# A change to a kernel

A Trainium2 kernel in raw Bass. Each change is traced through the code before it is run; then its result is given, and at the end why.

## The inputs

From the reference program:

~~~python
kernel_name = 'mk_conv_seq_d1_conv_nchw512_1da565'
_drawn_inputs = setup_inputs
def setup_inputs(seed: int = 0):
    np.random.seed(seed)
    _w = jnp.asarray
    def _rec_inputs():
        import jax
        import jax.numpy as jnp
        _gk = jax.random.key(seed)
        x = 7.22e-05 + 1 * jax.random.normal(jax.random.fold_in(_gk, 1), (16, 512, 32, 32), jnp.float32)
        return x
    x = _rec_inputs()
    def _L0_conv_setup():
        import jax, jax.numpy as jnp
        import numpy as np
        NUM_HEADS = 8
        NUM_GROUPS = 32
        EPS = 1e-05
        def group_norm(x, w, b):
            B, C, H, W = x.shape
            xg = x.reshape(B, NUM_GROUPS, -1)
            mean = xg.mean(axis=-1, keepdims=True)
            var = xg.var(axis=-1, keepdims=True)
            xg = (xg - mean) * jax.lax.rsqrt(var + EPS)
            return xg.reshape(B, C, H, W) * w[None, :, None, None] + b[None, :, None, None]
        key = jax.random.key(seed)
        ks = jax.random.split(key, 3)
        B, C, H, W = (16, 512, 32, 32)
        x = jax.random.normal(ks[0], (B, C, H, W), dtype=jnp.float32)
        norm_w = jnp.ones((C,), jnp.float32)
        norm_b = jnp.zeros((C,), jnp.float32)
        qkv_w = jax.random.normal(ks[1], (3 * C, C), dtype=jnp.float32) * C ** (-0.5)
        qkv_b = jnp.zeros((3 * C,), jnp.float32)
        proj_w = jax.random.normal(ks[2], (C, C), dtype=jnp.float32) * C ** (-0.5)
        proj_b = jnp.zeros((C,), jnp.float32)
        return {'x': x, 'norm_w': norm_w, 'norm_b': norm_b, 'qkv_w': qkv_w, 'qkv_b': qkv_b, 'proj_w': proj_w, 'proj_b': proj_b}
    _L0_conv_all = _L0_conv_setup()
    _L0_conv_in = {k: v for k, v in _L0_conv_all.items() if k in ('norm_w', 'norm_b', 'qkv_w', 'qkv_b', 'proj_w', 'proj_b', )}
    del _L0_conv_all
    return {
        "x": x,
        "L0_conv_norm_w": _L0_conv_in["norm_w"],
        "L0_conv_norm_b": _L0_conv_in["norm_b"],
        "L0_conv_qkv_w": _L0_conv_in["qkv_w"],
        "L0_conv_qkv_b": _L0_conv_in["qkv_b"],
        "L0_conv_proj_w": _L0_conv_in["proj_w"],
        "L0_conv_proj_b": _L0_conv_in["proj_b"],
    }
def setup_inputs(seed=0):
    import zlib
    import numpy as np
    out = dict(_drawn_inputs(seed))
    spreads = {'L0_conv_norm_w': (1.0, 0.2),
     'L0_conv_norm_b': (0.0, 0.1),
     'L0_conv_qkv_b': (0.0, 0.1),
     'L0_conv_proj_b': (0.0, 0.1)}
    factors = {}
    for name, (base, spread) in spreads.items():
        noise = np.random.default_rng([zlib.crc32(name.encode()), seed]).standard_normal(out[name].shape)
        drawn = base * np.exp(spread * noise) if base else spread * noise
        out[name] = jnp.asarray(drawn.astype(out[name].dtype))
    for name, factor in factors.items():
        out[name] = (out[name] * factor).astype(out[name].dtype)
    return out
~~~

## The kernel

This version passes the check below. Parts that the changes do not touch are left out, as marked.

~~~python
from contextlib import ExitStack
from dataclasses import dataclass
import numpy as np
import concourse.bass as bass
from concourse import mybir
ALU = mybir.AluOpType
ACT = mybir.ActivationFunctionType
AX_X = mybir.AxisListType.X
F32 = mybir.dt.float32
F16 = mybir.dt.float16
P = 128
GROUPS = 32
# ... lines 13 to 15 left out
STRIDE = 8
# ... lines 17 to 19 left out
class Step:
    loop: object
    k: int
    def __add__(self, n):
        return Step(self.loop, self.k + n)
    def __sub__(self, n):
        return Step(self.loop, self.k - n)
    def of_image(self):
        return Step(self.loop, self.k - self.k % 4)
    def at(self, a, b=0):
        return a * self.k + b if self.loop is None else self.loop * (STRIDE * a) + (a * self.k + b)
def build_attention_block(nc, x, norm_w, norm_b, qkv_w, qkv_b, proj_w, proj_b, ident_in, group_in, out):
    B, C, H, W = x.shape
    L = H * W
    HEADS = 8
    D = C // HEADS
    CT = C // P
    LT = L // P
    PAIRS = HEADS // 2
    T = B * PAIRS
    HALF = L // 2
    QT = HALF // P
    SLOTS = LT
    ROWS = 3 * C + C
    RT = ROWS // P
    AHEAD = CT + 2
    SCALE = float(D) ** -0.5
    assert D == 64 and HALF == 512 and CT == 4 and LT == 8 and PAIRS == CT and T % 2 == 0
    PERIODS = 4
    ROW = 32
    K0, K1, Q0, Q1, V0, V1, O0, O1 = range(8)
    FIRST = ((0, K0), (0, Q0), (0, K1), (0, Q1), (0, V0), (0, V1), (1, K0))
    RANK = {K0: 1, Q0: 2, K1: 3, Q1: 4}
    MAXES_AHEAD = 10
    x_tiles = x.rearrange("b (t p) h w -> (b t) p (h w)", p=P)
    out_tiles = out.rearrange("b (t p) h w -> (b t) p (h w)", p=P)
    value_rows = nc.dram_tensor("value_rows", [2, C], F32, kind="Internal").ap()
    neg_rows = nc.dram_tensor("neg_rows", [4, HALF], F32, kind="Internal").ap()
    inverse_sums = nc.dram_tensor("inverse_sums", [4, HALF], F32, kind="Internal").ap()
    with ExitStack() as ctx:
        def sb(name, shape, dt=F32):
            return ctx.enter_context(nc.sbuf_tensor(name, shape, dt))
        def sem(name):
            return ctx.enter_context(nc.semaphore(name))
# ... lines 64 to 67 left out
        h_hi = sb("h_hi", [P, 2 * CT, L], F16)
        h_lo = sb("h_lo", [P, 2 * CT, L], F16)
        o_hi = sb("o_hi", [P, 2 * PAIRS, L], F16)
        o_lo = sb("o_lo", [P, 2 * PAIRS, L], F16)
# ... lines 72 to 82 left out
        prob = [prob_all[:, i] for i in range(SLOTS)]
        key_sums_all = sb("key_sums_all", [P, 4, 2, HALF])
        key_sums = [[key_sums_all[:, 2 * par + i] for i in range(2)] for par in range(2)]
        z_rows = sb("z_rows", [P, HALF])
        z_cols = sb("z_cols", [P, 4, QT])
        z_inv = sb("z_inv", [P, 4, QT])
        denom = [sb(f"denom{i}", [P, HALF]) for i in range(2)]
        o_raw = [[sb(f"o_raw{par}{i}", [P, HALF]) for i in range(2)] for par in range(2)]
        ident = sb("ident", [P, P])
        group_mean = sb("group_mean", [P, P])
        ones = sb("ones", [P, 32])
# ... lines 94 to 101 left out
        bias = sb("bias", [P, RT])
        row_max = sb("row_max", [P, RT])
        row_scale = sb("row_scale", [P, RT])
# ... lines 105 to 110 left out
        g_mean = sb("g_mean", [P, AHEAD])
        dev = sb("dev", [P, AHEAD])
        dev2 = sb("dev2", [P, AHEAD])
        spread = sb("spread", [P, AHEAD])
        var_eps = sb("var_eps", [P, AHEAD])
        rstd = sb("rstd", [P, AHEAD])
# ... lines 117 to 128 stand in the diff
            return row_homes[t // 8][:, (t % 8) * C : (t % 8 + 4) * C].rearrange("p (t c) -> p t c", c=C)
        def x_home(m):
            home = (o_hi, o_lo)[m // CT][:, 2 * (m % CT) : 2 * (m % CT) + 2, :]
            return home.rearrange("p a l -> p (a l)").bitcast(F32)
        rows = key_sums_all[:, 0:2].rearrange("p i h l -> p (i h l)").rearrange("p (r c) -> p r c", r=4)
        NORM_W, NORM_B, V_BIAS, V_SCALE = range(4)
        tiles = [ctx.enter_context(nc.psum_tensor(f"tile{i}", [P, 2, HALF], F32)) for i in range(3)]
        pv = ctx.enter_context(nc.psum_tensor("pv", [P, HALF], F32))
        side = ctx.enter_context(nc.psum_tensor("side", [P, HALF], F32))
        turns = (side[:], pv[:])
# ... lines 139 to 162 left out
        s_qkhi = sem("s_qkhi")
        s_qklo = sem("s_qklo")
        s_vnew = sem("s_vnew")
# ... lines 166 to 168 left out
        s_out = sems("s_out")
# ... lines 170 to 172 left out
        s_pool = sem("s_pool")
        s_max = sem("s_max")
        s_maxed = sem("s_maxed")
# ... lines 176 to 178 left out
        s_sub = sem("s_sub")
        s_nbias = sem("s_nbias")
        s_z = sem("s_z")
        s_zrow = sem("s_zrow")
        s_zcols = sem("s_zcols")
        s_zinv = sem("s_zinv")
        s_zdram = sem("s_zdram")
        s_denom = sem("s_denom")
# ... lines 187 to 200 stand in the diff
                one(Step(None, k), before=k > 0, proj=k >= PAIRS)
            rounds = (T - AHEAD - PAIRS - 1) // STRIDE
# ... lines 203 to 211 stand in the diff
            ahead = t.loop is not None or k < T - 2
            proj = k >= PAIRS
            return [(t + 1, Q0) if qkv else None, (t + 1, V0) if qkv else None,
                    (t + 1, K1) if qkv else None, (t + 1, V1) if qkv else None,
                    (t + 1, Q1) if qkv else None, (t - PAIRS, O0) if proj else None,
                    (t + 2, K0) if ahead else None, (t - PAIRS, O1) if proj else None]
# ... lines 218 to 221 left out
        def side_before(t, b):
            groups = (side_groups(t - 1) if t.loop is not None or t.k > 0 else [(Step(None, 1), K0)]) + side_groups(t)[:b]
            return [g for g in groups if g][-1]
        def side_number(t, b):
            if t.loop is not None:
                return t.at(8, len(FIRST) - 2 * PAIRS + b)
# ... lines 228 to 237 stand in the diff
                sp.wait_ge(semaphore, value)
                sp.sem_inc(s_passed["sp"], 1)
            sp.dma_start(rows[:, NORM_W, :], norm_w.rearrange("(a c) -> a c", a=1).to_broadcast([P, C])).then_inc(s_setup_in, 16)
            sp.dma_start(rows[:, NORM_B, :], norm_b.rearrange("(a c) -> a c", a=1).to_broadcast([P, C])).then_inc(s_setup_in, 16)
            with nc.allow_non_contiguous_dma(reason="biases, once"):
                sp.dma_start(bias_in[:, 0 : RT - CT], qkv_b.rearrange("(t p) -> p t", p=P)).then_inc(s_setup_in, 16)
                sp.dma_start(bias_in[:, RT - CT : RT], proj_b.rearrange("(t p) -> p t", p=P)).then_inc(s_setup_in, 16)
            sp.dma_start(ident[:], ident_in).then_inc(s_setup_in, 16)
            sp.dma_start(group_mean[:], group_in).then_inc(s_setup_in, 16)
            for m in range(AHEAD):
                sp.dma_start(x_home(m), x_tiles[m, :, :]).then_inc(s_xn, 16)
            qkv_rows = qkv_w.rearrange("(t p) c -> p t c", p=P)
            for part in (2, 0, 1):
                sp.dma_start(w_rows(CT * part), qkv_rows[:, CT * part : CT * (part + 1), :]).then_inc(s_w_in[part], 16)
            sp.dma_start(w_rows(3 * CT), proj_w.rearrange("(t p) c -> p t c", p=P)).then_inc(s_w_in[3], 16)
            sp.wait_ge(s_vscale, 1)
            with nc.allow_non_contiguous_dma(reason="scales and biases, once"):
                sp.dma_start(value_rows[0, :].rearrange("(t p) -> p t", p=P), row_scale[:, 2 * CT : 3 * CT]).then_inc(s_vscale_out, 16)
                sp.dma_start(value_rows[1, :].rearrange("(t p) -> p t", p=P), bias[:, 2 * CT : 3 * CT]).then_inc(s_vscale_out, 16)
# ... lines 257 to 261 left out
            def spread_maxima(t, qh):
                wait_passed(s_mboth, t.at(2, qh + 1))
                rows_of = neg_rows[2 * qh : 2 * qh + 2, :]
                sp.dma_start(rows_of.rearrange("h (p j) -> p h j", j=QT), neg_both[qh][:]).then_inc(s_mdram[qh], 16)
                wait_passed(s_mdram[qh], t.at(16, 32))
                for h in range(2):
                    sp.dma_start(shift[qh][:, h, :], neg_rows[2 * qh + h : 2 * qh + h + 1, :].to_broadcast([P, HALF])).then_inc(s_shift[qh], 16)
            def sum_columns(t):
                wait_passed(s_zrow, t.at(1, 1))
                for row in range(4):
                    sp.dma_start(z_cols[:, row, :], z_rows[ROW * row : ROW * row + 1, :]).then_inc(s_zcols, 16)
            def denominators(t):
                wait_passed(s_zinv, t.at(1, 1))
                wait_passed(s_denom, t.at(64, 64))
                sp.dma_start(inverse_sums.rearrange("h (p j) -> p h j", j=QT), z_inv[:]).then_inc(s_zdram, 16)
                wait_passed(s_omul, t.at(2, 2))
                wait_passed(s_zdram, t.at(16, 32))
                for row in range(4):
                    qh, h = divmod(row, 2)
                    sp.dma_start(denom[qh][D * h : D * h + D, :], inverse_sums[row : row + 1, :].to_broadcast([D, HALF])).then_inc(s_denom, 16)
            def load_residual(o):
                wait_passed(s_y, o.at(2, 2))
                for qh in range(2):
                    sp.dma_start(x_res[qh][:], x_tiles[ds(o.at(1), 1), :, qh * HALF : (qh + 1) * HALF].rearrange("a p l -> p (a l)")).then_inc(s_res[qh], 16)
            def store(o, qh):
                wait_passed(s_y, o.at(2, 2 + qh + 1))
                sp.dma_start(out_tiles[ds(o.at(1), 1), :, qh * HALF : (qh + 1) * HALF].rearrange("a p l -> p (a l)"), y_tile[qh][:]).then_inc(s_out[qh], 16)
            spread_maxima(Step(None, 0), 0)
            def pair(t, par, before, qkv, ahead, norm, proj):
                if norm:
                    wait_passed(s_hlo, t.at(1, AHEAD))
# ... lines 293 to 297 left out
                if before:
                    denominators(t - 1)
                spread_maxima(t, 1)
                if proj:
                    load_residual(t - PAIRS)
                if qkv:
# ... lines 304 to 327 stand in the diff
        def _(pe):
            pe.wait_ge(s_setup_in, 16 * 6)
            def group_product(m, n=1):
                pe.wait_ge(s_stats, m.at(1, n))
                pe.matmul(tiles[2][:, 0, 0:n], group_mean[:], mean_var[:, 0:n, 0], start=True, stop=True).then_inc(s_gmean, n)
            def group_spread(m, n=1):
                pe.wait_ge(s_spread, m.at(1, n))
                pe.matmul(tiles[2][:, 0, 8 : 8 + n], group_mean[:], spread[:, 0:n], start=True, stop=True).then_inc(s_gvar, n)
            group_product(Step(None, 0), AHEAD)
            group_spread(Step(None, 0), AHEAD)
            pe.wait_ge(s_vareps, AHEAD)
            for t in range(RT):
                pe.wait_ge(s_wrow, t + 1)
                if t >= 2:
                    pe.wait_ge(s_wlo, t - 1)
                for c in range(CT):
# ... lines 344 to 352 stand in the diff
                    mm = pe.matmul(bank, w_lo[:, c, w0 : w0 + P], r_hi, start=False, stop=(c == CT - 1))
                return mm
            def value_products(of, slot, vh, bank):
                for lt in range(4 * vh, 4 * vh + 4):
                    dst = bank[:, (lt % 4) * P : (lt % 4 + 1) * P]
                    for c in range(CT):
# ... lines 359 to 362 left out
                        mm = pe.matmul(dst, hl, wh, start=False, stop=(c == CT - 1))
                return mm
            def side_read(target, group):
                if group in (V0, V1):
                    pe.wait_ge(s_vnew, target.at(2, group - V0 + 1))
                elif group in (O0, O1):
                    pe.wait_ge(s_yproj, target.at(2, group - O0 + 1))
                else:
                    pe.wait_ge(s_qklo, target.at(4, RANK[group]))
            def side_product(target, group, bank=side[:]):
                slot = CT * (target.k // CT % 2)
                of = target.k % CT
                if group in (V0, V1):
                    mm = value_products(of, slot, group - V0, bank)
                elif group in (O0, O1):
                    mm = projection_products(3 * C + P * of, o_hi, o_lo, slot, group - O0, bank)
                elif group in (K0, K1):
                    mm = projection_products(C + P * of, h_hi, h_lo, slot, group - K0, bank)
                else:
                    mm = projection_products(P * of, h_hi, h_lo, slot, group - Q0, bank)
                mm.then_inc(s_side_full, 1)
            def max_tile(par, qh, i, bank):
                j, kh = divmod(i, 2)
                for h in range(2):
                    r = slice(D * h, D * h + D)
                    mm = pe.matmul(bank[:, h, :], q_hi[par][r, qh * HALF + j : (qh + 1) * HALF : QT],
                                   k_hi[par][r, kh * HALF : (kh + 1) * HALF], start=True, stop=True)
                mm.then_inc(s_max, 1)
            def maximum(t, par, p, m, qkv):
# ... lines 392 to 409 left out
            def last_of_tile_2(t, p, qkv):
                if MAXES_AHEAD - LT + 4 * p + 2 < 8 or qkv:
                    pe.wait_ge(s_maxed, t.at(2 * LT, MAXES_AHEAD + 4 * p + 3))
                else:
                    pe.wait_ge(s_sub, t.at(2 * LT, 4 * p + 4))
            def scores(t, par, u, bank):
# ... lines 416 to 425 left out
                for h, r in enumerate(half_rows):
                    mm = pe.matmul(bank[:, h, :], k_lo[par][r, keys], q_hi[par][r, cols], start=False, stop=True)
                mm.then_inc(s_full, 1)
            def values(t, par, u):
                qh, kt = divmod(u, LT)
                if u == 0:
                    pe.wait_ge(s_vnew, t.at(2, 2))
                if kt == 0:
                    pe.wait_ge(s_oraw, t.at(2, qh + 1))
                pe.wait_ge(s_exp, t.at(2 * LT, u + 3))
                for h in range(2):
# ... lines 437 to 447 stand in the diff
                if use >= 2:
                    side_read(Step(None, FIRST[use - 2][0]), FIRST[use - 2][1])
                side_product(Step(None, target), group, turns[use % 2])
            pe.wait_ge(s_qkhi, 4)
            for n in range(MAXES_AHEAD):
                if n >= 3:
                    pe.wait_ge(s_maxed, n - 2)
                max_tile(0, n // 8, n % 8, tiles[n % 3])
            def side_of(t, k):
                if side_groups(t)[k]:
                    target, group = side_groups(t)[k]
                    if group in (Q0, K0):
                        pe.wait_ge(s_hlo, target.of_image().at(1, CT))
                    if group == O0:
                        pe.wait_ge(s_olo, t.of_image().at(2, 2))
                    side_read(*side_before(t, k))
                    side_product(target, group)
# ... lines 465 to 471 stand in the diff
                        pe.wait_ge(s_maxed, t.at(2 * LT, MAXES_AHEAD - 1))
                    else:
                        last_of_tile_2(t, p - 1, qkv)
                    if p == 1 and before:
                        pe.wait_ge(s_zrow, t.at(1))
                    if p == 2 and norm:
                        pe.wait_ge(s_spread, (t + AHEAD).at(1, 1))
# ... lines 479 to 484 stand in the diff
                    scores(t, par, u + 2, tiles[1])
                    maximum(t, par, p, 2, qkv)
                    for back in (4, 3, 2, 1):
                        if p > 0:
                            values(t, par, u - back)
                        elif before:
                            values(t - 1, 1 - par, 2 * LT - back)
                    maximum(t, par, p, 3, qkv)
                    pe.wait_ge(s_sub, t.at(2 * LT, u + 5))
# ... lines 494 to 500 stand in the diff
                    if p == 2 and norm:
# ... lines 502 to 575 stand in the diff
            act.sem_inc(s_oraw, 1)
            def normed_high(m, x_tile):
                act.wait_ge(s_xnorm, m.at(1, 1))
                act.sem_inc(s_passed["act"], 1)
                act.activation(h_hi[:, m.k % (2 * CT), :], x_tile, ACT.Copy).then_inc(s_hhi, 1)
            for m in range(AHEAD):
                normed_high(Step(None, m), x_home(m))
            for t in range(RT):
                act.wait_ge(s_wt, t + 1)
                act.activation(w_hi[:, :, t * P : (t + 1) * P], tiles[1 + t % 2][:, 0, :].rearrange("p (c r) -> p c r", c=CT),
                               ACT.Copy).then_inc(s_whi, 1)
            def side_out(use, target, group, bank=side[:]):
                par = target.k % 2
                act.wait_ge(s_side_full, use + 1)
                if group in (V0, V1):
                    vh = group - V0
                    act.activation(v[par][:, 4 * vh : 4 * vh + 4, :].rearrange("p t d -> p (t d)"), bank, ACT.Copy).then_inc(s_vnew, 1)
# ... lines 593 to 604 left out
            def projected(use, o, qh, bank=side[:]):
                r = 3 * CT + o.k % CT
                act.wait_ge(s_side_full, use + 1)
                act.wait_ge(s_out[qh], o.at(16, 16))
                act.activation(y_tile[qh][:], bank, ACT.Identity, bias=bias[:, r : r + 1], scale=row_scale[:, r : r + 1]).then_inc(s_yproj, 1)
            def exponentials(t, u):
                act.wait_ge(s_sub, t.at(2 * LT, u + 3))
                act.activation(prob[u % SLOTS], prob[u % SLOTS], ACT.Exp, bias=exp_bias[:, 0:1], scale=SCALE).then_inc(s_exp, 1)
            def spreads(m):
                act.wait_ge(s_gmean, m.at(1, 1))
                act.activation(neg_mean[:], tiles[2][:, 0, 0:1], ACT.Copy, scale=-1.0).then_inc(s_dve, 1)
                act.activation(dev[:, 0:1], tiles[2][:, 0, 0:1], ACT.Identity, bias=mean_var[:, 0, 0:1], scale=-1.0).then_inc(s_dve, 2)
                act.wait_ge(s_dve, m.at(3, 3))
                act.activation(spread[:, 0:1], dev[:, 0:1], ACT.Identity, bias=mean_var[:, 0, 1:2], scale=dev[:, 0:1]).then_inc(s_spread, 1)
            def variance(m):
                act.wait_ge(s_gvar, m.at(1, 1))
                act.activation(var_eps[:, 0:1], tiles[2][:, 0, 8:9], ACT.Identity, bias=eps[:, 0:1]).then_inc(s_vareps, 1)
            def normalise(m, x_tile):
                act.wait_ge(s_rstd, m.at(1, 1))
                act.activation(norm_bias[:], neg_mean[:], ACT.Copy, scale=rstd[:, 0:1]).then_inc(s_nbias, 1)
                act.wait_ge(s_nbias, m.at(1, 1 - AHEAD))
                act.activation(x_tile, x_tile, ACT.Identity, bias=norm_bias[:, 0:1], scale=rstd[:, 0:1]).then_inc(s_xnorm, 1)
            def output(t, qh):
                act.wait_ge(s_pv, t.at(2 * LT, SLOTS + LT * (qh + 1)))
# ... lines 629 to 638 stand in the diff
            for use, (target, group) in enumerate(FIRST):
                side_out(use, Step(None, target), group, turns[use % 2])
            def side_evacuated(t, k):
                if side_groups(t)[k]:
                    target, group = side_groups(t)[k]
                    if group >= O0:
                        projected(side_number(t, k), target, group - O0)
                    else:
                        side_out(side_number(t, k), target, group)
            def pair(t, par, before, qkv, ahead, norm, proj):
                for p in range(PERIODS):
                    if p == 2 and before:
                        output_high(t - 1, 0)
                        output_high(t - 1, 1)
                    exponentials(t, 4 * p)
                    side_evacuated(t, 2 * p)
                    exponentials(t, 4 * p + 1)
# ... lines 656 to 662 stand in the diff
                        output(t, 0)
                    if p == 2 and norm:
                        variance(t + AHEAD)
                    if p == 3 and norm:
                        normalise(t + AHEAD, x_norm[:])
# ... lines 668 to 695 stand in the diff
            def link(ins):
                chain[0] += 1
                ins.then_inc(s_setup_v, 1)
                dve.wait_ge(s_setup_v, chain[0])
            dve.sem_inc(s_y, 2)
            link(dve.memset(ones[:], 1.0))
# ... lines 702 to 706 left out
            dve.sem_inc(s_sub, 2)
            dve.wait_ge(s_setup_in, 16 * 6)
            def statistics(m, x_tiles_in):
                n = len(x_tiles_in)
                dve.wait_ge(s_xn, m.at(16, 16 * n))
                for i, x_tile in enumerate(x_tiles_in):
                    for half in range(2):
                        dve.bn_stats(stats[:, i, half, :], x_tile[:, half * HALF : (half + 1) * HALF]).then_inc(s_bn, 1)
# ... lines 715 to 790 left out
            def side_low(target, group, bank=side[:]):
                par = target.k % 2
# ... lines 793 to 802 left out
            def reduce_max(n, qh, i, bank):
                j, kh = divmod(i, 2)
                dve.wait_ge(s_max, n + 1)
                dve.tensor_reduce(neg_max[qh][:, :, j, kh], bank[:], AX_X, ALU.max, negate=True).then_inc(s_maxed, 1)
            def max_columns(t, qh):
                dve.wait_ge(s_maxed, t.at(16, 8 * qh + 8))
                dve.wait_ge(s_mdram[qh], t.at(16, 16))
                dve.tensor_reduce(neg_both[qh][:], neg_max[qh][:], AX_X, ALU.min).then_inc(s_mboth, 1)
            def shifted(t, u, bank):
                qh, kt = divmod(u, LT)
                if kt == 0:
                    dve.wait_ge(s_shift[qh], t.at(32, 32))
                dve.wait_ge(s_full, t.at(2 * LT, u + 1))
                dve.wait_ge(s_pv, t.at(2 * LT, u + 1))
                dve.wait_ge(s_pool, t.at(14, 7 * qh + max(kt, 1)))
                dve.tensor_tensor(prob[u % SLOTS], bank[:], shift[qh][:], ALU.add).then_inc(s_sub, 1)
            def inverses(t):
                dve.wait_ge(s_zcols, t.at(64, 128))
                dve.wait_ge(s_zdram, t.at(16, 16))
                dve.reciprocal(z_inv[:], z_cols[:]).then_inc(s_zinv, 1)
# ... lines 823 to 830 left out
            def maximum(t, p, m, qkv):
                step = MAXES_AHEAD - LT + 4 * p + m
                if step < 8 or qkv:
                    reduce_max(t.at(2 * LT, MAXES_AHEAD + 4 * p + m), 0 if 8 <= step < 16 else 1, step % 8, tiles[2 if m == 2 else 0])
                if step == 7:
                    max_columns(t, 1)
                if step == 15 and qkv:
                    max_columns(t + 1, 0)
# ... lines 839 to 849 stand in the diff
                    shifted(t, u + 2, tiles[1])
                    maximum(t, p, 2, qkv)
                    maximum(t, p, 3, qkv)
# ... lines 853 to 892 stand in the diff
            pool.sem_inc(s_pool, 7)
            pool.sem_inc(s_z, 2)
            pool.sem_inc(s_omul, 2)
            pool.sem_inc(s_zcols, 64)
            pool.sem_inc(s_zdram, 16)
            pool.sem_inc(s_denom, 64)
            pool.sem_inc(s_olo, 2)
            for i in range(2):
                pool.sem_inc(s_out[i], 16)
# ... lines 902 to 904 left out
            def normed_low(m, x_tile):
                pool.wait_ge(s_hhi, m.at(1, 1))
                hi, lo = (h[:, m.k % (2 * CT), :] for h in (h_hi, h_lo))
                pool.tensor_tensor(lo, x_tile, hi, ALU.subtract).then_inc(s_hlo, 1)
# ... lines 909 to 912 left out
            def add_keys(t, u):
                qh, kt = divmod(u, LT)
                if kt == 0:
                    return
                acc = key_sums[t.k % 2][qh]
                pool.wait_ge(s_exp, t.at(2 * LT, u + 3))
                if kt == 1:
                    pool.wait_ge(s_z, t.at(1, 1))
                    pool.tensor_tensor(acc, prob[u % SLOTS - 1], prob[u % SLOTS], ALU.add).then_inc(s_pool, 1)
                else:
                    pool.wait_ge(s_pool, t.at(14, 7 * qh + 7 + kt - 1))
                    pool.tensor_tensor(acc, acc, prob[u % SLOTS], ALU.add).then_inc(s_pool, 1)
            def add_residual(o, qh):
                pool.wait_ge(s_yproj, o.at(2, qh + 1))
                pool.wait_ge(s_res[qh], o.at(16, 16))
                pool.tensor_tensor(y_tile[qh][:], y_tile[qh][:], x_res[qh][:], ALU.add).then_inc(s_y, 1)
            def divide(t, qh):
                out = o_raw[t.k % 2][qh]
                pool.wait_ge(s_denom, t.at(64, 128))
                pool.wait_ge(s_oraw, t.at(2, qh + 2))
                pool.tensor_tensor(out[:], out[:], denom[qh][:], ALU.mult).then_inc(s_omul, 1)
            def output_low(t, qh):
                pool.wait_ge(s_ohi, t.at(2, qh + 1))
                lo, hi = (o[:, t.k % (2 * PAIRS), qh * HALF : (qh + 1) * HALF] for o in (o_lo, o_hi))
                pool.tensor_tensor(lo, o_raw[t.k % 2][qh][:], hi, ALU.subtract).then_inc(s_olo, 1)
            def pair(t, par, before, qkv, ahead, norm, proj):
                for p in range(PERIODS):
# ... lines 940 to 945 left out
                    for u in range(4 * p, 4 * p + 4):
                        add_keys(t, u)
                        if u == 5 and before:
                            divide(t - 1, 0)
                            divide(t - 1, 1)
                        if u == 8 and before:
                            output_low(t - 1, 0)
# ... lines 953 to 965 stand in the diff
    import concourse.bacc as _bacc
    from concourse import mybir as _mybir
    from concourse.bass_utils import run_bass_kernel_spmd as _run
    nc = _bacc.Bacc("TRN2", target_bir_lowering=False, num_devices=1)
    arrays, args = {}, []
# ... lines 971 to 983 left out
~~~

## The check

Each version is built for the chip and then run in the instruction-level simulator with its race detector on. The run must end, and the outputs must be finite and agree with the reference within bounds. A version can fail by a data race, a semaphore race, a deadlock, NaN or inf, wrong values, a read of memory that it has not written, or a refusal by the build. The simulator fills memory that was never written with NaN and refuses most reads of bytes that still belong to an earlier tile. The race detector takes semaphore waits and drains, with what follows from them, as order. Queue order serves between TensorE's matmuls and transposes, except in the row-tile case below; on another engine it does not order a compute instruction's write after an earlier compute instruction's read, whatever the distance. It also counts as data races, when nothing orders them, two engines on one PSUM bank and 32-partition quadrant, reads included; two matmuls from different row tiles of one tiling mode into one bank and quadrant; and two Pool instructions in which different Q7 cores both read or both write the same 16 partitions, the cores being counted from each operand's start partition. A wait on an engine's compute instruction covers its earlier compute instructions. Most reads of SBUF or PSUM bytes last written under another tensor's name are refused, padding included.

## Change 1, to the kernel above

~~~diff
--- before.py
+++ after.py
@@ -117,12 +117,6 @@
         minus_half = sb("minus_half", [P, AHEAD])
         row_homes = (prob_all[:, 0 : SLOTS // 2].rearrange("p a b l -> p (a b l)"),
                      prob_all[:, SLOTS // 2 :].rearrange("p a b l -> p (a b l)"))
-        def halves_of(home, c):
-            return home[:].rearrange("p a l -> p (a l)").bitcast(F32)[:, c * L : (c + 1) * L]
-        def last_x(c):
-            return halves_of(h_hi, c)
-        def last_y(c, qh):
-            return halves_of(h_lo, c)[:, qh * HALF : (qh + 1) * HALF]
         def w_row(t):
             return row_homes[t // 8][:, (t % 8) * C : (t % 8 + 1) * C]
         def w_rows(t):
@@ -187,14 +181,10 @@
         s_oraw = sem("s_oraw")
         s_omul = sem("s_omul")
         s_ohi = sem("s_ohi")
-        s_xlast = sem("s_xlast")
-        s_xbias = sem("s_xbias")
-        s_last = sem("s_last")
-        s_ylast = sem("s_ylast")
         s_olo = sem("s_olo")
         s_passed = {name: sem(f"s_passed_{name}") for name in ("sp", "act", "dve")}
         block = ctx.enter_context(nc.Block())
-        def steps(eng, pair, finish):
+        def steps(eng, pair, flush):
             def one(t, before=True, qkv=True, ahead=True, norm=True, proj=True):
                 pair(t, t.k % 2, before=before, qkv=qkv, ahead=ahead, norm=norm, proj=proj)
             for k in range(PAIRS + 1):
@@ -203,9 +193,9 @@
             with eng.Fori(0, rounds) as i:
                 for k in range(STRIDE):
                     one(Step(i, PAIRS + 1 + k))
-            for k in range(PAIRS + 1 + rounds * STRIDE, T - 1):
-                one(Step(None, k), ahead=k < T - 2, norm=k < T - AHEAD)
-            finish()
+            for k in range(PAIRS + 1 + rounds * STRIDE, T):
+                one(Step(None, k), qkv=k < T - 1, ahead=k < T - 2, norm=k < T - AHEAD)
+            flush()
         def side_groups(t):
             k = t.k if t.loop is None else PAIRS
             qkv = t.loop is not None or k < T - 1
@@ -228,10 +218,6 @@
             return len(FIRST) + sum(g is not None for k in range(t.k) for g in side_groups(Step(None, k))) + sum(
                 g is not None for g in side_groups(t)[:b])
         ALL_USES = len(FIRST) + 6 * T - 7 + 2 * (T - PAIRS)
-        LAST = Step(None, T - 1)
-        LAST_GROUPS = [(c, qh) for qh in range(2) for c in range(CT)]
-        last_banks = {(0, 0): tiles[1][:, 0, :], (1, 0): tiles[1][:, 1, :], (2, 0): tiles[2][:, 0, :], (3, 0): tiles[2][:, 1, :],
-                      (0, 1): tiles[0][:, 1, :], (1, 1): side[:], (2, 1): tiles[0][:, 0, :], (3, 1): pv[:]}
         @block.sync
         def _(sp):
             def wait_passed(semaphore, value):
@@ -304,24 +290,16 @@
                     spread_maxima(t + 1, 0)
                 if proj:
                     store(t - PAIRS, 0)
-            def finish():
-                store(LAST - 1 - PAIRS, 1)
-                spread_maxima(LAST, 1)
-                sum_columns(LAST - 1)
-                denominators(LAST - 1)
-                load_residual(LAST - PAIRS)
-                sp.wait_ge(s_vnew, 2 * T)
-                sp.wait_ge(s_qkhi, 4 * T)
-                for c in range(CT):
-                    sp.dma_start(last_x(c), x_tiles[T - PAIRS + c, :, :]).then_inc(s_xlast, 16)
-                for qh in range(2):
-                    store(LAST - PAIRS, qh)
-                sum_columns(LAST)
-                denominators(LAST)
-                for i, (c, qh) in enumerate(LAST_GROUPS):
-                    sp.wait_ge(s_ylast, i + 1)
-                    sp.dma_start(out_tiles[T - PAIRS + c, :, qh * HALF : (qh + 1) * HALF], last_y(c, qh)).then_inc(s_out[qh], 16)
-            steps(sp, pair, finish)
+            def flush():
+                last = Step(None, T - 1)
+                sum_columns(last)
+                store(last - PAIRS, 1)
+                denominators(last)
+                for k in range(T - PAIRS, T):
+                    load_residual(Step(None, k))
+                    for qh in range(2):
+                        store(Step(None, k), qh)
+            steps(sp, pair, flush)
             for i in range(2):
                 sp.wait_ge(s_out[i], 16 + 16 * T)
         @block.tensor
@@ -344,9 +322,9 @@
                     mm = pe.transpose(tiles[1 + t % 2][:, 0, c * P : (c + 1) * P], w_row(t)[:, c * P : (c + 1) * P], ident[:])
                 mm.then_inc(s_wt, 1)
             pe.wait_ge(s_wlo, RT)
-            def projection_products(w0, rhs_hi, rhs_lo, slot, half, bank, parts=range(CT)):
+            def projection_products(w0, rhs_hi, rhs_lo, slot, half, bank):
                 cols = slice(half * HALF, (half + 1) * HALF)
-                for c in parts:
+                for c in range(CT):
                     r_hi, r_lo = (r[:, slot + c, cols] for r in (rhs_hi, rhs_lo))
                     pe.matmul(bank, w_hi[:, c, w0 : w0 + P], r_hi, start=(c == 0), stop=False)
                     pe.matmul(bank, w_hi[:, c, w0 : w0 + P], r_lo, start=False, stop=False)
@@ -437,11 +415,11 @@
                     mm = pe.matmul(pv[D * h : D * h + D, :], v[par][:, kt, D * h : D * h + D], prob[u % SLOTS][:, h, :],
                                    start=(kt == 0), stop=(kt == LT - 1))
                 mm.then_inc(s_pv, 1)
-            def key_totals(t, par, bank):
+            def key_totals(t, par):
                 pe.wait_ge(s_pool, t.at(14, 21))
                 for row in range(4):
                     qh, h = divmod(row, 2)
-                    mm = pe.matmul(bank[ROW * row : ROW * row + ROW, 0, :], ones[:], key_sums[par][qh][:, h, :], start=True, stop=True)
+                    mm = pe.matmul(tiles[2][ROW * row : ROW * row + ROW, 0, :], ones[:], key_sums[par][qh][:, h, :], start=True, stop=True)
                 mm.then_inc(s_z, 1)
             pe.wait_ge(s_hlo, CT)
             for use, (target, group) in enumerate(FIRST):
@@ -465,7 +443,8 @@
             def pair(t, par, before, qkv, ahead, norm, proj):
                 for p in range(PERIODS):
                     u = 4 * p
-                    maximum(t, par, p, 0, qkv)
+                    if p == 0:
+                        pe.wait_ge(s_maxed, t.at(2 * LT, MAXES_AHEAD - 2))
                     pe.wait_ge(s_sub, t.at(2 * LT, u + 2))
                     scores(t, par, u, tiles[1])
                     if p == 0:
@@ -479,6 +458,7 @@
                     if p == 3 and norm:
                         pe.wait_ge(s_vareps, (t + AHEAD).at(1, 1))
                     scores(t, par, u + 1, tiles[2])
+                    maximum(t, par, p, 0, qkv)
                     side_of(t, 2 * p)
                     maximum(t, par, p, 1, qkv)
                     pe.wait_ge(s_sub, t.at(2 * LT, u + 3))
@@ -494,7 +474,7 @@
                     scores(t, par, u + 3, tiles[1])
                     if p == 0 and before:
                         last_of_tile_2(t, p, qkv)
-                        key_totals(t - 1, 1 - par, tiles[2])
+                        key_totals(t - 1, 1 - par)
                     if p == 1 and norm:
                         last_of_tile_2(t, p, qkv)
                         group_product(t + AHEAD)
@@ -502,74 +482,20 @@
                         last_of_tile_2(t, p, qkv)
                         group_spread(t + AHEAD)
                     side_of(t, 2 * p + 1)
-            def last_totals():
-                pe.wait_ge(s_zrow, T - 1)
-                pe.wait_ge(s_pool, 7 + 14 * (T - 1) + 11)
-                sums = key_sums[1]
-                def rows_of(qh, h):
-                    return tiles[0][ROW * (2 * qh + h) : ROW * (2 * qh + h + 1), 0, :]
-                for h in range(2):
-                    pe.matmul(rows_of(0, h), ones[:], sums[0][:, h, :], start=True, stop=True)
-                for h in range(2):
-                    pe.matmul(rows_of(1, h), ones[:], sums[1][:, h, :], start=True, stop=False)
-                for u in range(13, 16):
-                    for h in range(2):
-                        mm = pe.matmul(rows_of(1, h), ones[:], prob[u % SLOTS][:, h, :], start=False, stop=(u == 15))
-                mm.then_inc(s_z, 1)
-            def last_products(c, qh, parts):
-                slot = CT * ((T - 1) // CT % 2)
-                return projection_products(3 * C + P * c, o_hi, o_lo, slot, qh, last_banks[c, qh], parts)
-            def finish():
-                first = 2 * LT * (T - 1)
-                for e in range(6):
-                    if e == 0:
-                        pe.wait_ge(s_maxed, first + MAXES_AHEAD)
-                        pe.wait_ge(s_sub, first + 2)
-                    if e >= 3:
-                        pe.wait_ge(s_maxed, first + MAXES_AHEAD + e - 2)
-                    max_tile(1, 1, 2 + e, tiles[e % 3])
-                    if e == 2:
-                        for u in range(2 * LT - 4, 2 * LT):
-                            values(LAST - 1, 0, u)
-                side_of(LAST, 5)
-                pe.wait_ge(s_maxed, first + 2 * LT - 2)
-                key_totals(LAST - 1, 0, tiles[0])
-                for b in range(LT):
-                    for e in range(2):
-                        if b == 0:
-                            pe.wait_ge(s_maxed, first + 2 * LT - 1 + e)
-                        else:
-                            pe.wait_ge(s_sub, first + 2 * b + e + 1)
-                        scores(LAST, 1, 2 * b + e, tiles[1 + e])
-                    if b == 0:
-                        side_of(LAST, 7)
-                    else:
-                        values(LAST, 1, 2 * b - 2)
-                        values(LAST, 1, 2 * b - 1)
-                values(LAST, 1, 2 * LT - 2)
-                values(LAST, 1, 2 * LT - 1)
-                last_totals()
-                pe.wait_ge(s_olo, 2 + 2 * (T - 2))
-                for c, qh in LAST_GROUPS:
-                    if (c, qh) == (0, 0):
-                        pe.wait_ge(s_sub, first + 2 * LT + 1)
-                    if (c, qh) == (2, 0):
-                        pe.wait_ge(s_sub, first + 2 * LT + 2)
-                    if (c, qh) == (1, 1):
-                        side_read(LAST - PAIRS, O1)
-                    if (c, qh) == (2, 1):
-                        pe.wait_ge(s_zrow, T)
-                    if (c, qh) == (3, 1):
-                        pe.wait_ge(s_oraw, 1 + 2 * T)
-                    last_products(c, qh, (0, 1))
-                pe.wait_ge(s_olo, 2 + 2 * (T - 1))
-                for c, qh in LAST_GROUPS:
-                    last_products(c, qh, (2,))
-                for c, qh in LAST_GROUPS:
-                    if c == 0:
-                        pe.wait_ge(s_olo, 2 + 2 * (T - 1) + qh + 1)
-                    last_products(c, qh, (3,)).then_inc(s_last, 1)
-            steps(pe, pair, finish)
+            def flush():
+                last = Step(None, T - 1)
+                for u in range(2 * LT - 4, 2 * LT):
+                    values(last, 1, u)
+                last_of_tile_2(last, PERIODS - 1, False)
+                key_totals(last, 1)
+                pe.wait_ge(s_olo, 2 + 2 * T)
+                side_read(Step(None, T - 1 - PAIRS), O1)
+                for c in range(CT):
+                    for group in (O0, O1):
+                        if c > 0:
+                            side_read(Step(None, T - PAIRS + c - 1), group)
+                        side_product(Step(None, T - PAIRS + c), group, turns[group % 2])
+            steps(pe, pair, flush)
         @block.scalar
         def _(act):
             act.sem_inc(s_exp, 2)
@@ -629,10 +555,10 @@
                 if t.loop is not None or t.k > 0:
                     act.wait_ge(s_olo, t.at(2, qh - 1))
                 act.activation(o_raw[t.k % 2][qh][:], pv[:], ACT.Copy).then_inc(s_oraw, 1)
-            def total_rows(t, bank):
+            def total_rows(t):
                 act.wait_ge(s_z, t.at(1, 3))
                 act.wait_ge(s_zcols, t.at(64, 64))
-                act.activation(z_rows[:], bank[:, 0, :], ACT.Copy).then_inc(s_zrow, 1)
+                act.activation(z_rows[:], tiles[2][:, 0, :], ACT.Copy).then_inc(s_zrow, 1)
             def output_high(t, qh):
                 act.wait_ge(s_omul, t.at(2, qh + 3))
                 act.activation(o_hi[:, t.k % (2 * PAIRS), qh * HALF : (qh + 1) * HALF], o_raw[t.k % 2][qh][:], ACT.Copy).then_inc(s_ohi, 1)
@@ -656,7 +582,7 @@
                     exponentials(t, 4 * p + 2)
                     if p == 0 and before:
                         output(t - 1, 1)
-                        total_rows(t - 1, tiles[2])
+                        total_rows(t - 1)
                     if p == 1 and norm:
                         spreads(t + AHEAD)
                     if p == 2:
@@ -668,28 +594,16 @@
                         normed_high(t + AHEAD, x_norm[:])
                     exponentials(t, 4 * p + 3)
                     side_evacuated(t, 2 * p + 1)
-            def finish():
-                output(LAST - 1, 1)
-                side_evacuated(LAST, 5)
-                total_rows(LAST - 1, tiles[0])
-                for b in range(LT):
-                    if b == 5:
-                        output(LAST, 0)
-                    exponentials(LAST, 2 * b)
-                    exponentials(LAST, 2 * b + 1)
-                    if b == 0:
-                        side_evacuated(LAST, 7)
+            def flush():
+                last = Step(None, T - 1)
+                output(last, 1)
+                total_rows(last)
                 for qh in range(2):
-                    output_high(LAST - 1, qh)
-                output(LAST, 1)
-                total_rows(LAST, tiles[0])
-                act.wait_ge(s_xlast, 16 * CT)
-                for c in range(CT):
-                    r = 3 * CT + c
-                    act.activation(last_x(c), last_x(c), ACT.Identity, bias=bias[:, r : r + 1]).then_inc(s_xbias, 1)
-                for qh in range(2):
-                    output_high(LAST, qh)
-            steps(act, pair, finish)
+                    output_high(last, qh)
+                for k in range(T - PAIRS, T):
+                    for qh in range(2):
+                        projected(ALL_USES + 2 * (k - T + PAIRS) + qh, Step(None, k), qh, turns[qh])
+            steps(act, pair, flush)
         @block.vector
         def _(dve):
             chain = [0]
@@ -839,11 +753,11 @@
             def pair(t, par, before, qkv, ahead, norm, proj):
                 for p in range(PERIODS):
                     u = 4 * p
-                    maximum(t, p, 0, qkv)
                     if p == 1 and before:
                         inverses(t - 1)
                     shifted(t, u, tiles[1])
                     shifted(t, u + 1, tiles[2])
+                    maximum(t, p, 0, qkv)
                     maximum(t, p, 1, qkv)
                     if side_groups(t)[2 * p]:
                         side_low(*side_groups(t)[2 * p])
@@ -853,40 +767,9 @@
                     shifted(t, u + 3, tiles[1])
                     if norm and p == 0:
                         statistics(t + AHEAD, [x_norm[:]])
-            def divide(t, qh):
-                out = o_raw[t.k % 2][qh]
-                dve.wait_ge(s_denom, t.at(64, 128))
-                dve.wait_ge(s_oraw, t.at(2, qh + 2))
-                dve.tensor_tensor(out[:], out[:], denom[qh][:], ALU.mult).then_inc(s_omul, 1)
-            def output_low(t, qh):
-                dve.wait_ge(s_ohi, t.at(2, qh + 1))
-                lo, hi = (o[:, t.k % (2 * PAIRS), qh * HALF : (qh + 1) * HALF] for o in (o_lo, o_hi))
-                dve.tensor_tensor(lo, o_raw[t.k % 2][qh][:], hi, ALU.subtract).then_inc(s_olo, 1)
-            def finish():
-                first = 2 * LT * (T - 1)
-                for e in range(6):
-                    reduce_max(first + MAXES_AHEAD + e, 1, 2 + e, tiles[e % 3])
-                max_columns(LAST, 1)
-                for u in range(2 * LT):
-                    shifted(LAST, u, tiles[1 + u % 2])
-                    if u == 6:
-                        inverses(LAST - 1)
-                for qh in range(2):
-                    divide(LAST - 1, qh)
-                for qh in range(2):
-                    output_low(LAST - 1, qh)
-                inverses(LAST)
-                for qh in range(2):
-                    divide(LAST, qh)
-                for qh in range(2):
-                    output_low(LAST, qh)
-                for i, (c, qh) in enumerate(LAST_GROUPS):
-                    r = 3 * CT + c
-                    dve.wait_ge(s_last, i + 1)
-                    dve.wait_ge(s_xbias, c + 1)
-                    dve.scalar_tensor_tensor(last_y(c, qh), last_banks[c, qh], row_scale[:, r : r + 1],
-                                             last_x(c)[:, qh * HALF : (qh + 1) * HALF], ALU.mult, ALU.add).then_inc(s_ylast, 1)
-            steps(dve, pair, finish)
+            def flush():
+                inverses(Step(None, T - 1))
+            steps(dve, pair, flush)
         @block.gpsimd
         def _(pool):
             pool.sem_inc(s_pv, SLOTS)
@@ -953,13 +836,15 @@
                             output_low(t - 1, 1)
                         if u == 10 and norm:
                             inverse_spread(t + AHEAD)
-            def finish():
-                add_residual(LAST - 1 - PAIRS, 1)
-                for u in range(13):
-                    add_keys(LAST, u)
+            def flush():
+                add_residual(Step(None, T - 1 - PAIRS), 1)
                 for qh in range(2):
-                    add_residual(LAST - PAIRS, qh)
-            steps(pool, pair, finish)
+                    divide(Step(None, T - 1), qh)
+                    output_low(Step(None, T - 1), qh)
+                for k in range(T - PAIRS, T):
+                    for qh in range(2):
+                        add_residual(Step(None, k), qh)
+            steps(pool, pair, flush)
 _INS = ["x", "L0_conv_norm_w", "L0_conv_norm_b", "L0_conv_qkv_w", "L0_conv_qkv_b", "L0_conv_proj_w", "L0_conv_proj_b"]
 def kernel(**inputs):
     import numpy as _np
~~~

### Trace

**Step 1. Hunks in order.**
- SBUF views: `halves_of`, `last_x`, `last_y` go (aliases of `h_hi`, `h_lo`).
- Semaphores `s_xlast`, `s_xbias`, `s_last`, `s_ylast` go.
- `steps`: the tail runs to `T` with `qkv=k < T - 1`, then `flush()`.
- `LAST`, `LAST_GROUPS`, `last_banks` go.
- SP: `flush` does sums, stores, denominators and residuals.
- PE: `parts` and the `bank` argument go. `maximum(..., 0)` (tile 0) moves behind `scores` u and u+1. A wait on `s_maxed` is added at p == 0. `flush` uses tile 2, `pv`, `side`.
- ACT: `total_rows` reads `tiles[2]`; `flush` calls `projected` with `turns[qh]`.
- DVE: `maximum(t, p, 0, qkv)` moves behind two `shifted`; `flush` is `inverses`.
- Pool: `flush` divides, writes the low parts and adds residuals.

**Step 2. Does a removed name survive?** Every user of the `last_*` helpers and of the four semaphores stood in the old `finish` bodies, all removed. DVE's copies of `divide` and `output_low` go, while Pool's own stay printed. The remaining printed `projection_products` calls pass six arguments, which fits the new signature.

**Step 3. Tile 1 and tile 2 at the start of a pair.** The prologue puts n = 7 in tile 1, n = 8 in tile 2, n = 9 in tile 0. For t = 0, `scores(0)` into tile 1 needs reduction 7, hence `s_maxed` ≥ 8; the new wait is `MAXES_AHEAD - 2` = 8. Tile 2 needs 9, and the kept wait is `MAXES_AHEAD - 1`. For later t the last tile 1 content is u = 15 of t-1, and `s_sub` ≥ 16t + 2, with 2 pre-added, covers all its shifts. For p > 0, `last_of_tile_2(t, p - 1, qkv)` still stands ahead of u+1. Both tiles are safe.

**Step 4. Tile 0 for the moved maximum.** It needs the previous m = 3 reduction, a count of 16t + 10 + 4p. The body of PE's `maximum` is left out. In the old order nothing printed in front of it waited for n = 9 at t = 0 (the last prologue wait is 7), so whatever held tile 0 lies inside that function, which moves whole. The sequence of max tiles m = 0..3 is unchanged on both engines, so `s_max` and `s_maxed` numbers still pair up.

**Step 5. Can the new order make a cycle?** PE runs scores u, scores u+1, max 0, side 2p, max 1, a wait for shift u, scores u+2. DVE runs shift u, shift u+1, max 0, max 1, side_low, shift u+2. The two lists agree. Shifts 4 and 5 need `s_pv` for values 12 and 13 of t-1, which PE issues in p = 0. Side 2p waits for group 2p-1, which ACT evacuates after exponential 4p-1, and that shift ended the previous period. `shifted(t, 8)` needs `s_shift[1]`, fed by `max_columns(t, 1)` at p = 1, m = 1 (step 7), before p = 2. `inverses(t-1)` needs `z_cols`, from key totals in p = 0. There is no cycle.

**Step 6. Write after read on DVE.** VectorE program order alone does not order these. Step 2 (p = 0, m = 0) writes `neg_max[1]`, last read by `max_columns(t-1, 1)`; `shifted(t-1, 8)` waited on `s_shift[1]`, which follows that read through `s_mboth`. Steps 8 to 15 write `neg_max[0]` after `shifted(t, 0)` waited on `s_shift[0]`. The shift DMA into `shift[1]` follows `s_mboth`, which lies behind `shifted(t-1, 15)`. All are ordered.

**Step 7. The tail pair t = 63.** rounds = 53 // 8 = 6, so the static tail is 53..63. At 63, `side_groups` holds only (59, O0) at 5 and (59, O1) at 7. Maxima run for steps 2..7, bringing `s_maxed` to 1008 + 16. `last_of_tile_2` takes the `s_sub` branch from p = 1 on, and 4p + 4 covers shift 4p + 1, the last in tile 2. Key totals of 62 sit in tile 2 at p = 0, and `s_zrow` ≥ 63 at p = 1 follows ACT's read.

**Step 8. PE flush.** Values 12..15 with par 1 = 63 % 2 continue `pv` at kt = 4, since p = 3 of the pair did 8..11. `last_of_tile_2(last, 3, False)` waits for 16·63 + 16, that is shift 13, the last reader of tile 2. `key_totals` waits `s_pool` ≥ 14·63 + 21 = 7 + 14·64, all the pair's adds. `s_olo` ≥ 130 = 2 + 128 covers both low parts of 63, and through `s_ohi` and `s_omul` also ACT's `output(63, 1)`, so `pv` is free. `side` waits `s_yproj` ≥ 120 = 60·2. Do later rounds overwrite an unread bank? c = 1 waits 121 for O0 and 122 for O1, exactly the two evacuations. Slots 4 + c hold images 60..63 mod 8, as required.

**Step 9. ACT flush numbers.** `ALL_USES` = 7 + 377 + 120 = 504. The uses are 63·5 + 62 = 377 projections of q, k, v; 120 outputs; 7 first ones. So use 504 waits `s_side_full` ≥ 505, PE's first flush product. O0 = 6 takes `turns[0]`, O1 takes `turns[1]`, matching `turns[qh]`. `output(last, 1)` waits `s_olo` ≥ 126 = 2 + 2·62, freeing `o_raw[1][1]`. `total_rows` waits `s_z` ≥ 66 = 2 + 64 and `s_zcols` ≥ 4096 = 64 + 63·64. `projected(60, qh)` waits `s_out` ≥ 976 = 16 + 60·16, the stores of 0..59. Each count is reachable, and none is too small.

**Step 10. SP, DVE and Pool chain.** SP waits `s_zrow` 64, moves columns, stores (59, 1) at `s_y` 122, which Pool's first flush add supplies. `inverses` waits `s_zcols` 63·64 + 128 = 64 + 64². `denominators` waits `s_omul` 128 = 2 + 126, reached by Pool's divides of 62 at u = 5. Pool's `divide(63, 0)` waits `s_denom` 4160 = 64 + 4096 and `s_oraw` 128 = 1 + 127. ACT's `output_high` then gets 129, Pool's low part gets `s_ohi` 127, PE proceeds, ACT projects. `load_residual(k)` waits for both earlier adds, so `x_res` is not overwritten early. Store k precedes load k+1, and `projected(61)` needs only store 60. The final `s_out` is 16 + 16·64. SP pair lines 293 to 297 and Pool lines 940 to 945 are left out; the old `finish` redid the delayed items in a way that fits the new flush.

**Step 11. Bank conflicts and operands.** The Trainium skill's PSUM page makes any two engines on one bank and quadrant collide. In flush ACT reads `side` while PE writes `pv`, which are distinct tensors, and from c = 1 on each reuse waits on `s_yproj`. Pool's flush operands are all SBUF, as that page demands of GpSimd.

**Step 12. Weighing.** No fault was found. The riskiest access is the flush product into `pv` after ACT's last read, closed by `pe.wait_ge(s_olo, 2 + 2 * T)`; next is scores into tile 1 at t = 0, closed by the added `s_maxed` wait. The residual doubt lies in the hidden body of `maximum`. The forecast is that the version will pass.

Verdict before the run: it passes the check (chance of passing: 90 in 100).

### Result

The version passed the check. It also gave the right result on a Trainium2 chip.

## Why change 1 passed

A near version failed with a data race:

~~~text
PsumBankConflict: PSUM bank conflict (core 0): PE WRITE(tile1) and the earlier DVE READ(tile1) both use PSUM bank 2, partitions 0-31, and nothing orders them: the earlier instruction is DVE instruction #134 and engine PE is only synchronized with DVE instructions through #133.
Prior Instruction I-14467 : DVE TensorReduce wait:S[s_max]>=8 out=[dt.float32@neg_max0_set+7:[[16, 128], [8, 2]]] in=[dt.float32@tile1_set:[[1024, 128], [512, 2], [1, 512]]] op=AluOpType.max axis=AxisListType.X negate=True  update:S[s_maxed]++1
[cut]
~~~

From that version to this one:

~~~diff
--- before.py
+++ after.py
@@ -444,4 +444,6 @@
                 for p in range(PERIODS):
                     u = 4 * p
+                    if p == 0:
+                        pe.wait_ge(s_maxed, t.at(2 * LT, MAXES_AHEAD - 2))
                     pe.wait_ge(s_sub, t.at(2 * LT, u + 2))
                     scores(t, par, u, tiles[1])
~~~

Tile 1 at the very first pair was the exposed place. In the prologue, `max_tile(0, n // 8, n % 8, tiles[n % 3])` puts n = 7 in tile 1. The last prologue wait, at n = 9, is `s_maxed` ≥ 7 and leaves the eighth reduction uncovered. `scores(t, par, u, tiles[1])` at u = 0 then follows a wait for `s_sub` ≥ 2, which DVE's own `dve.sem_inc(s_sub, 2)` meets in advance.

The added `pe.wait_ge(s_maxed, t.at(2 * LT, MAXES_AHEAD - 2))` asks for 8 at t = 0, exactly that reduction. For later pairs the `s_sub` wait of 16t + 2 already covers the last shift out of tile 1.

The near version lacked only these two lines. Its message names DVE #134, a TensorReduce waiting `s_max>=8`, with PE synchronized only through #133: n = 7 in tile 1. The message calls this a bank conflict, and the PSUM page says that two engines on one bank and quadrant at the same time collide on the chip.

Before the change, `maximum(t, par, p, 0, qkv)` stood ahead of the scores. Its max goes to tile 0 after n = 9, so its body likely waited for `s_maxed` ≥ 10, which covers n = 7. That body is not printed.

The trace in hindsight. The forecast was right. Step 3 decided it: n = 7 in tile 1, 8 needed, and the new wait equal to 8. The near run confirms that this wait is needed. No step's argument is found false; only a word in step 8 is wrong, since 60..63 are the four pairs of the last image and not images. Step 4 rested on the left-out body of PE's `maximum`, and step 10 on SP and Pool lines that are left out. The pass settles those doubts for the simulator; the chip gave the right result as well. Step 12 ranked the flush write into `pv` first and tile 1 second, while the near version broke at tile 1; removing the `pv` wait is not run.

To carry over. When an instruction is moved behind others on its queue, list the waits that went with it, and check at the first trip whether the remaining waits are already met by semaphore increments made in advance.
